# A change to a kernel

A Trainium2 kernel in raw Bass. Each change is traced through the code before it is run; then its result is given, and at the end why.

## The inputs

From the reference program:

~~~python
kernel_name = 'mk_gnn_preln_d2_gnn_r8_a943b3'
~~~

The reference program's inputs, by name, type and shape:

~~~text
x: float32 [1250, 512]
src: int32 [20000]
dst: int32 [20000]
edge_attr_64: float32 [20000, 64]
L0_gnn_W1: float32 [1088, 512]
L0_gnn_b1: float32 [512]
L0_gnn_W2: float32 [512, 512]
L0_gnn_b2: float32 [512]
L0_gnn_W3: float32 [1024, 512]
L0_gnn_b3: float32 [512]
L0_gnn_W4: float32 [512, 512]
L0_gnn_b4: float32 [512]
L0_gnn_gamma: float32 [512]
L0_gnn_beta: float32 [512]
L1_gnn_W_self: float32 [512, 512]
L1_gnn_W_neigh: float32 [512, 512]
L1_gnn_bias: float32 [512]
L1_gnn_gamma: float32 [512]
L1_gnn_beta: float32 [512]
~~~

## The kernel

This version passes the check below. Parts that the changes do not touch are left out, as marked.

~~~python
from contextlib import ExitStack
import numpy as np
import concourse.bass as bass
from concourse import mybir
F32 = mybir.dt.float32
F32R = mybir.dt.float32r
I32 = mybir.dt.int32
BF16 = mybir.dt.bfloat16
ALU = mybir.AluOpType
ACT = mybir.ActivationFunctionType
AX = mybir.AxisListType
P = 128
D = 512
C = D // P
DE = 64
N_NODES = 1250
N_EDGES = 20000
NT = -(-N_NODES // P)
NP = NT * P
NG = NT // 2
ET = -(-N_EDGES // P)
ET += ET % 2
EP = ET * P
PAIRS = ET // 2
QUADS = -(-ET // 4)
LAST_QUAD = ET - 4 * (QUADS - 1)
GW = 2 * P
LAST_BASE = NP - P
EPS = 1e-5
EXP_CAP = float(2.0 ** 30)
Z_CAP = 20.0
LN2 = float(np.log(2.0))
SET_NAME = "natural_log_exp_and_others"
W_ORDER = ["W1a", "W1b", "W3a", "W2", "W3b", "W4", "Ws", "Wn"]
W_SLOT = {"W1a": 0, "W1b": 1, "W3a": 2, "W2": 3, "W3b": 0, "W4": 1, "Ws": 2, "Wn": 3}
def build(nc, x, src_t, dst_t, dst_r, ea_t, ident_d, iota_d, w, v, out):
    assert NT % 2 == 0 and PAIRS % 2 == 1 and PAIRS >= 7 and QUADS % 2 == 0
    def scratch(name, shape, dt=F32):
        return nc.dram_tensor(name, shape, dt, kind="Internal").ap()
    tab_a = scratch("tab_a", [NP, D])
    tab_b = scratch("tab_b", [NP, D])
    tab_h = scratch("tab_h", [NP, D])
    tab_h2 = scratch("tab_h2", [NP, D])
    base_d = scratch("base_d", [1, QUADS], I32)
    span_d = scratch("span_d", [1, QUADS], I32)
    ctx = ExitStack()
    with ctx:
        top = [-(-nc.sbuf_base // 64) * 64]
        def sb(name, shape, dt=F32):
            size = int(np.prod(shape[1:])) * (2 if dt == BF16 else 4)
            t = nc.alloc_sbuf_tensor_at(name, shape, dt, offset=top[0])
            top[0] += -(-size // 64) * 64
            assert top[0] <= nc.sbuf_usable_end, (name, top[0])
            return t
        def sem(name):
            return ctx.enter_context(nc.semaphore(name))
# ... lines 57 to 69 left out
        iota = sb("iota", [P, P])
        windows = sb("windows", [P, NT])
        src_i = sb("src_i", [P, 4 * QUADS], I32)
        dst_i = sb("dst_i", [P, 4 * QUADS], I32)
        dst_f = sb("dst_f", [P, 4 * QUADS])
        dst_rel = sb("dst_rel", [P, 4 * QUADS])
        base_b = sb("base_b", [P, QUADS], I32)
        span_row = sb("span_row", [1, QUADS], I32)
        span_max = sb("span_max", [1, 1], I32)
        phase = top[0]
        w1c_raw = sb("w1c_raw", [P, D])
        b2raw = sb("b2raw", [P, D])
        b1b = sb("b1b", [P, D])
        xin = [sb(f"xin{j}", [P, D]) for j in range(2)]
        hout = [sb(f"hout{j}", [P, D]) for j in range(2)]
        hT_hi = sb("hT_hi", [P, C, GW], F32R)
        hT_lo = sb("hT_lo", [P, C, GW], F32R)
        a_sb = [sb(f"a_sb{j}", [P, D]) for j in range(2)]
        b_sb = [sb(f"b_sb{j}", [P, D]) for j in range(2)]
        dr = sb("dr", [QUADS, 4 * P], I32)
        dr_min = sb("dr_min", [QUADS, 1])
        dr_max = sb("dr_max", [QUADS, 1])
        dr_base = sb("dr_base", [QUADS, 1], I32)
        dr_span = sb("dr_span", [QUADS, 1], I32)
        bn0 = sb("bn0", [P, 2, 6])
        mv0 = sb("mv0", [P, 2, 2])
        rs0 = sb("rs0", [P, 2, 4])
        top[0] = phase
        ga = [sb(f"ga{q}", [P, 2, D]) for q in range(2)]
        gb = [sb(f"gb{q}", [P, 2, D]) for q in range(2)]
        idx_ab = [sb(f"idx_ab{q}", [P, 4], I32) for q in range(2)]
        r1 = sb("r1", [P, 2, D])
        r2 = [sb(f"r2{q}", [P, 2, D]) for q in range(2)]
        h1f = sb("h1f", [P, 2, D])
        h1_hi = [sb(f"h1_hi{q}", [P, C, GW], F32R) for q in range(2)]
        h1_lo = [sb(f"h1_lo{q}", [P, C, GW], F32R) for q in range(2)]
        ea_raw = [sb(f"ea_raw{q}", [P, GW]) for q in range(2)]
        ea_st = [sb(f"ea_st{q}", [P, GW], F32R) for q in range(2)]
        onehot = [sb(f"onehot{j}", [P, P]) for j in range(4)]
        end1 = top[0]
        top[0] = phase
        x1 = sb("x1", [P, NT, D])
        g_hi = sb("g_hi", [P, C, GW], F32R)
        g_lo = sb("g_lo", [P, C, GW], F32R)
        z3 = sb("z3", [P, 2, D])
        r3 = sb("r3", [P, 2, D])
        u_hi = sb("u_hi", [P, C, GW], F32R)
        u_lo = sb("u_lo", [P, C, GW], F32R)
        xt = [sb(f"xt{j}", [P, D]) for j in range(2)]
        ht = [sb(f"ht{j}", [P, D]) for j in range(2)]
        h2o = [sb(f"h2o{j}", [P, D]) for j in range(2)]
        bn2 = sb("bn2", [P, 2, 6])
        mv2 = sb("mv2", [P, 2, 2])
        rs2 = sb("rs2", [P, 2, 4])
        gr = [z3[:, 0, :], z3[:, 1, :], r3[:, 0, :], r3[:, 1, :]]
        idx_r = [sb(f"idx_r{h}", [P, 4], I32) for h in range(2)]
        one3 = [sb(f"one3{j}", [P, P]) for j in range(4)]
        count3 = [sb(f"count3{j}", [P, P], BF16) for j in range(4)]
        psum = ctx.enter_context(nc.psum_tensor("psum", [P, 8, D], F32))
        s_const = sem("const_in")
        s_wraw = [sem(f"w_raw_in{i}") for i in range(2)]
        s_xin = [sem(f"x_in{j}") for j in range(2)]
        s_tabh = [sem(f"h_stored{j}") for j in range(2)]
        s_taba = [sem(f"a_stored{j}") for j in range(2)]
        s_tabb = [sem(f"b_stored{j}") for j in range(2)]
        s_based = sem("base_stored")
        s_basein = sem("base_in")
        s_ga = [[sem(f"a_rows{q}{j}") for j in range(2)] for q in range(2)]
        s_gb = [[sem(f"b_rows{q}{j}") for j in range(2)] for q in range(2)]
        s_ea = [sem(f"edge_attr_in{q}") for q in range(2)]
        s_ht2 = [sem(f"node_rows_in{j}") for j in range(2)]
        s_h2st = [sem(f"h2_stored{j}") for j in range(2)]
        s_gr = [sem(f"h2_rows{j}") for j in range(4)]
        s_out = [sem(f"out_stored{j}") for j in range(2)]
        s_b2clear = sem("b2_rows_cleared")
        s_ones = sem("ones_set")
        s_ones_r = sem("ones_r_set")
        s_apart = sem("apart")
        s_b2 = sem("b2_steps")
        s_whi = sem("w_hi_ready")
        s_wlo = sem("w_lo_ready")
        s_ix = sem("index_steps")
        s_bn = sem("ln0_stats")
        s_mv = sem("ln0_moments")
        s_ln = sem("ln0_log")
        s_rstd = sem("ln0_rstd")
        s_nmr = sem("ln0_shift")
        s_h = sem("h_ready")
        s_hTp = sem("hT_in_psum")
        s_hThi = sem("hT_hi_ready")
        s_hT = sem("hT_ready")
        s_aps = sem("a_in_psum")
        s_bps = sem("b_in_psum")
        s_aev = sem("a_copied")
        s_bev = sem("b_copied")
        s_pps = sem("p_in_psum")
        s_pev = sem("p_copied")
        s_idx = sem("gather_index")
        s_eahi = sem("edge_attr_hi")
        s_east = sem("edge_attr_split")
        s_ab = sem("a_plus_b")
        s_pre1 = sem("z1_in_psum")
        s_e1, s_c1, s_q1, s_l1, s_x1 = (sem(f"mish1_{k}") for k in ("exp", "cap", "square", "log", "quotient"))
        s_h1 = sem("h1_chunks")
        s_h1hi = sem("h1_hi_ready")
        s_h1s = sem("h1_split")
        s_pre2 = sem("z2_in_psum")
        s_e2, s_c2, s_q2, s_l2, s_x2 = (sem(f"mish2_{k}") for k in ("exp", "cap", "square", "log", "quotient"))
        s_msg = sem("messages")
        s_hot = sem("onehot_ready")
        s_seg = sem("segment_in_psum")
        s_agg = sem("segment_added")
        s_edge_done = sem("agg_complete")
        s_pe_edge = sem("pe_edges_done")
        s_ghi = sem("agg_hi")
        s_gs = sem("agg_split")
        s_z3p = sem("z3_in_psum")
        s_z3 = sem("z3_ready")
# ... lines 188 to 209 left out
        s_hot3 = sem("onehot3_ready")
        s_seg3 = sem("segment3_in_psum")
        s_agg3 = sem("segment3_added")
        s_n3 = sem("neighbours_complete")
# ... lines 214 to 230 left out
        def since(eng, s, value):
            if not isinstance(value, int) or value > 0:
                eng.wait_ge(s, value)
        def over_groups(eng, body):
            body(0)
            with eng.Fori(1, NG) as g:
                body(g)
        def apart(eng):
            eng.sem_inc(s_apart, 1)
        def three_pass(pe, o, a_hi, a_lo, b_hi, b_lo, first, last):
            pe.matmul(o, a_hi, b_hi, start=first, stop=False)
            pe.matmul(o, a_hi, b_lo, start=False, stop=False)
            return pe.matmul(o, a_lo, b_hi, start=False, stop=last)
        @block.sync
        def _(sp):
            def load_w(k):
                if k >= 2:
                    sp.wait_ge(s_wlo, k - 1)
                sp.dma_start(w_raw[k % 2][:], w[W_ORDER[k]].rearrange("(c p) n -> p c n", p=P)
                             ).then_inc(s_wraw[k % 2], 16)
# ... lines 251 to 258 left out
            sp.dma_start(iota[:], iota_d[:, 0:P].partition_broadcast(P)).then_inc(s_const, 16)
            sp.dma_start(windows[:], iota_d[:, P:].partition_broadcast(P)).then_inc(s_const, 16)
            sp.dma_start(b1b[:], v["b1"].partition_broadcast(P)).then_inc(s_const, 16)
            for k in vec:
# ... lines 263 to 273 left out
            def stores(g, last):
                for j in range(2):
                    n = 2 * g + j
                    sp.wait_ge(s_h, n + 1)
                    sp.dma_start(tab_h[bass.ds(n * P, P), :], hout[j][:]).then_inc(s_tabh[j], 16)
                    if not last:
                        sp.dma_start(xin[j][:], x[bass.ds((n + 2) * P, P), :]).then_inc(s_xin[j], 16)
                for j in range(2):
# ... lines 282 to 291 left out
            sp.dma_start(span_row[:], span_d).then_inc(s_basein, 16)
            with sp.Fori(0, NG - 1) as g:
                stores(g, False)
            stores(NG - 1, True)
            def load_ea(m, c):
                p = 2 * m + c
                for half in range(2):
                    sp.dma_start(ea_raw[c % 2][half * DE:(half + 1) * DE, :],
                                 ea_t[:, bass.ds(p * GW, GW)]).then_inc(s_ea[c % 2], 16)
# ... lines 301 to 307 left out
            for k in (4, 5, 6):
                load_w(k)
            with sp.Fori(1, (PAIRS - 1) // 2) as m:
                for c in range(2):
                    sp.wait_ge(s_east, 2 * m + c - 1)
# ... lines 313 to 318 left out
            def rows_in(g):
                for j in range(2):
                    n = 2 * g + j
                    sp.dma_start(xt[j][:], x[bass.ds(n * P, P), :]).then_inc(s_ht2[j], 16)
                    sp.dma_start(ht[j][:], tab_h[bass.ds(n * P, P), :]).then_inc(s_ht2[j], 16)
            def h2_out(g):
                for j in range(2):
                    n = 2 * g + j
                    sp.wait_ge(s_h2, n + 1)
                    sp.dma_start(tab_h2[bass.ds(n * P, P), :], h2o[j][:]).then_inc(s_h2st[j], 16)
            rows_in(0)
            with sp.Fori(0, NG - 1) as g:
                h2_out(g)
                sp.wait_ge(s_x1r, 2 * g + 2)
                rows_in(g + 1)
            h2_out(NG - 1)
            with sp.Fori(0, NG) as g:
                for j in range(2):
                    n = 2 * g + j
# ... lines 338 to 343 left out
        def _(pool):
# ... lines 345 to 347 left out
            def split_w(k):
                slot = W_SLOT[W_ORDER[k]]
                pool.wait_ge(s_whi, k + 1)
                pool.tensor_tensor(w_lo[slot][:], w_raw[k % 2][:], w_hi[slot][:].bitcast(F32),
                                   ALU.subtract).then_inc(s_wlo, 1)
            for k in range(4):
                split_w(k)
            def gather(m, c):
# ... lines 356 to 359 left out
                pool.wait_ge(s_idx, 2 * p + 2)
                apart(pool)
                for j in range(2):
                    pool.indirect_dma_start(
                        out=ga[q][:, j, :], out_offset=None, in_=tab_a,
                        in_offset=bass.IndirectOffsetOnAxis(ap=idx_ab[q][:, j:j + 1], axis=0)
                    ).then_inc(s_ga[q][j], 16)
                    pool.indirect_dma_start(
                        out=gb[q][:, j, :], out_offset=None, in_=tab_b,
                        in_offset=bass.IndirectOffsetOnAxis(ap=idx_ab[q][:, 2 + j:3 + j], axis=0)
                    ).then_inc(s_gb[q][j], 16)
            for j in range(2):
                pool.wait_ge(s_tabh[j], 16 * NG)
                pool.wait_ge(s_taba[j], 16 * NG)
                pool.wait_ge(s_tabb[j], 16 * NG)
            pool.wait_ge(s_pev, NG)
            gather(0, 0)
            gather(0, 1)
            for k in (4, 5, 6):
                split_w(k)
            def h1_low(m, c):
                p = 2 * m + c
                pool.wait_ge(s_h1hi, p + 1)
                pool.tensor_tensor(h1_lo[c % 2][:], h1f[:].rearrange("p a b -> p (a b)").rearrange(
                    "p (c e) -> p c e", c=C), h1_hi[c % 2][:].bitcast(F32), ALU.subtract).then_inc(s_h1s, 1)
            def step(m, c, more=True):
                p = 2 * m + c
                if more:
                    pool.wait_ge(s_pre1, p + 1)
                    gather(m, c + 2)
                h1_low(m, c)
            with pool.Fori(0, (PAIRS - 3) // 2) as m:
                step(m, 0)
                step(m, 1)
            step((PAIRS - 3) // 2, 0)
            step((PAIRS - 3) // 2, 1, False)
            step((PAIRS - 1) // 2, 0, False)
            split_w(7)
            with pool.Fori(0, NG) as g:
                for j in range(2):
                    n = 2 * g + j
                    pool.wait_ge(s_ht2[j], 32 * g + 32)
                    pool.tensor_tensor(ht[j][:], ht[j][:], vec["b4"][:], ALU.add).then_inc(s_hb, 1)
                    pool.tensor_tensor(xt[j][:], xt[j][:], vec["beta0"][:], ALU.add).then_inc(s_xb, 1)
            for j in range(2):
                pool.wait_ge(s_h2st[j], 16 * NG)
            def gather3(quad, h, count=4, first=False):
                t = 4 * quad
                if not first:
                    pool.wait_ge(s_seg3, t - 3)
                pool.tensor_copy(idx_r[h][:, 0:count], src_i[:, bass.ds(t, count)]).then_inc(s_idx3, 1)
                for j in range(count):
                    if j == 0:
                        pool.wait_ge(s_idx3, quad + 1)
                    elif not first:
                        pool.wait_ge(s_seg3, t + j - 3)
                    apart(pool)
                    pool.indirect_dma_start(
                        out=gr[j], out_offset=None, in_=tab_h2,
                        in_offset=bass.IndirectOffsetOnAxis(ap=idx_r[h][:, j:j + 1], axis=0)).then_inc(s_gr[j], 16)
            gather3(0, 0, first=True)
            gather3(1, 1)
            with pool.Fori(1, ET // 8) as k:
                for h in range(2):
                    gather3(2 * k + h, h)
            for quad in range(ET // 8 * 2, -(-ET // 4)):
                gather3(quad, quad % 2, min(4, ET - 4 * quad))
            with pool.Fori(0, NT) as n:
                pool.tensor_tensor(x1[:, bass.ds(n, 1), :].rearrange("p a d -> p (a d)"),
                                   x1[:, bass.ds(n, 1), :].rearrange("p a d -> p (a d)"),
                                   vec["beta1"][:], ALU.add).then_inc(s_xb4, 1)
        @block.scalar
        def _(act):
            act.preload_act_table_set(SET_NAME)
            def nodes0(g):
                for j in range(2):
                    n = 2 * g + j
                    act.wait_ge(s_mv, n + 1)
                    act.activation(rs0[:, j, 0:1], mv0[:, j, 1:2], ACT.Ln, bias=EPS).then_inc(s_ln, 1)
                    act.wait_ge(s_ln, n + 1)
                    act.activation(rs0[:, j, 1:2], rs0[:, j, 0:1], ACT.Exp, scale=-0.5).then_inc(s_rstd, 1)
                    act.wait_ge(s_nmr, n + 1)
                    since(act, s_tabh[j], 16 * g)
                    act.activation(hout[j][:], xin[j][:], ACT.Relu, bias=rs0[:, j, 2:3],
                                   scale=rs0[:, j, 1:2]).then_inc(s_h, 1)
                for j in range(2):
                    n = 2 * g + j
                    act.wait_ge(s_aps, n + 1)
                    since(act, s_taba[j], 16 * g)
                    act.activation(a_sb[j][:], psum[:, 2 + j, :], ACT.Copy).then_inc(s_aev, 1)
                act.wait_ge(s_pps, g + 1)
                for c in range(C):
                    ins = act.activation(keep[:, bass.ds(g, 1), c * GW:(c + 1) * GW].rearrange("p a d -> p (a d)"),
                                         psum[:, 6 + c // 2, (c % 2) * GW:(c % 2 + 1) * GW],
                                         ACT.Identity, bias=b3col[:, c:c + 1])
                ins.then_inc(s_pev, 1)
            over_groups(act, nodes0)
            def e1(m, c):
                act.wait_ge(s_pre1, 2 * m + c + 1)
                act.activation(r1[:], psum[:, 0:2, :], ACT.Exp).then_inc(s_e1, 1)
            def sq1(m, c):
                act.wait_ge(s_c1, 2 * m + c + 1)
                act.activation(r1[:], r1[:], ACT.Square, bias=1.0).then_inc(s_q1, 1)
            def ln1(m, c):
                act.wait_ge(s_q1, 2 * m + c + 1)
                act.activation(r1[:], r1[:], ACT.Ln, bias=1.0).then_inc(s_l1, 1)
            def x1q(m, c):
                act.wait_ge(s_l1, 2 * m + c + 1)
                act.activation(r1[:], r1[:], ACT.Exp, bias=LN2, scale=-1.0).then_inc(s_x1, 1)
            def e2(m, c):
                act.wait_ge(s_pre2, 2 * (2 * m + c) + 2)
                q = c % 2
                act.activation(r2[q][:], psum[:, 2 + 2 * q:4 + 2 * q, :], ACT.Exp, scale=-1.0).then_inc(s_e2, 1)
            def sq2(m, c):
                act.wait_ge(s_c2, 2 * m + c + 1)
                act.activation(r2[c % 2][:], r2[c % 2][:], ACT.Square, bias=1.0).then_inc(s_q2, 1)
            def ln2(m, c):
                act.wait_ge(s_q2, 2 * m + c + 1)
                act.activation(r2[c % 2][:], r2[c % 2][:], ACT.Ln, bias=1.0).then_inc(s_l2, 1)
            def x2q(m, c):
                act.wait_ge(s_l2, 2 * m + c + 1)
                act.activation(r2[c % 2][:], r2[c % 2][:], ACT.Exp, bias=LN2, scale=-1.0).then_inc(s_x2, 1)
            def step(m, c):
                e1(m, c + 1)
                sq2(m, c - 1)
                sq1(m, c + 1)
                ln2(m, c - 1)
                ln1(m, c + 1)
                x1q(m, c + 1)
                x2q(m, c - 1)
                e2(m, c)
# ... lines 491 to 495 left out
            e2(0, 0)
            with act.Fori(0, (PAIRS - 3) // 2) as m:
                step(m, 1)
                step(m, 2)
# ... lines 500 to 507 left out
            def rstd(n, j, s_m, s_l, s_r, k):
                act.wait_ge(s_m, k)
                act.activation(rs2[:, j, 0:1], mv2[:, j, 1:2], ACT.Ln, bias=EPS).then_inc(s_l, 1)
                act.wait_ge(s_l, k)
                act.activation(rs2[:, j, 1:2], rs2[:, j, 0:1], ACT.Exp, scale=-0.5).then_inc(s_r, 1)
            def nodes2(g):
                act.wait_ge(s_c3, g + 1)
                act.activation(r3[:], r3[:], ACT.Exp).then_inc(s_e3, 1)
                act.wait_ge(s_e3, g + 1)
                act.activation(r3[:], r3[:], ACT.Square, bias=1.0).then_inc(s_q3, 1)
                act.wait_ge(s_q3, g + 1)
                act.activation(r3[:], r3[:], ACT.Ln, bias=1.0).then_inc(s_l3, 1)
                act.wait_ge(s_l3, g + 1)
                act.activation(r3[:], r3[:], ACT.Exp, bias=LN2, scale=-1.0).then_inc(s_x3, 1)
                for j in range(2):
                    n = 2 * g + j
# ... lines 524 to 529 left out
            over_groups(act, nodes2)
            with act.Fori(0, NG) as g:
                for j in range(2):
                    rstd(None, j, s_mv4, s_ln4, s_rstd4, 2 * g + j + 1)
        @block.vector
        def _(dve):
            dve.memset(ones_r[:].bitcast(F32), 1.0).then_inc(s_ones_r, 1)
            def split_w(k):
                slot = W_SLOT[W_ORDER[k]]
                dve.wait_ge(s_wraw[k % 2], 16 * (k // 2 + 1))
                dve.tensor_copy(w_hi[slot][:], w_raw[k % 2][:]).then_inc(s_whi, 1)
            N_CONST = 16 * (1 + 3 + 2 + 1 + len(vec) + C + 2 + 2)
            def ln0(g, j):
                n = 2 * g + j
                dve.wait_ge(s_xin[j], 16 * g + 16)
                apart(dve)
                dve.bn_stats(bn0[:, j, :], xin[j][:]).then_inc(s_bn, 1)
                dve.wait_ge(s_bn, n + 1)
                apart(dve)
                dve.bn_aggr(mv0[:, j, :], bn0[:, j, :]).then_inc(s_mv, 1)
                dve.wait_ge(s_rstd, n + 1)
                dve.wait_ge(s_mv, n + 1)
                dve.tensor_scalar(rs0[:, j, 2:3], mv0[:, j, 0:1], -1.0, rs0[:, j, 1:2],
                                  ALU.mult, ALU.mult).then_inc(s_nmr, 1)
# ... lines 554 to 575 left out
            dve.wait_ge(s_ix, 2)
            dve.tensor_scalar(dr_min[:], dr_min[:], float(LAST_BASE), None, ALU.min).then_inc(s_ix, 1)
            dve.wait_ge(s_ix, 3)
            dve.tensor_copy(dr_base[:], dr_min[:]).then_inc(s_ix, 1)
            dve.tensor_tensor(dr_span[:], dr_max[:], dr_min[:], ALU.subtract).then_inc(s_ix, 1)
            dve.tensor_copy(w1c_hi[:], w1c_raw[:]).then_inc(s_b2, 1)
            dve.tensor_scalar(b2rows[:], b2raw[:], -1.0, None, ALU.mult).then_inc(s_b2, 1)
            dve.wait_ge(s_b2, 2)
            dve.tensor_tensor(w1c_lo[:], w1c_raw[:], w1c_hi[:].bitcast(F32), ALU.subtract).then_inc(s_b2, 1)
# ... lines 585 to 598 left out
            def ea_split(m, c):
                q = c % 2
                p = 2 * m + c
                dve.wait_ge(s_ea[q], 32 * (m + c // 2) + 32)
                dve.tensor_copy(ea_st[q][:], ea_raw[q][:]).then_inc(s_eahi, 1)
                dve.wait_ge(s_eahi, p + 1)
                dve.tensor_tensor(ea_st[q][DE:P, :], ea_raw[q][DE:P, :], ea_st[q][DE:P, :].bitcast(F32),
                                  ALU.subtract).then_inc(s_east, 1)
            def ab_sum(m, c):
                q = c % 2
                for j in range(2):
                    dve.wait_ge(s_ga[q][j], 16 * (m + c // 2) + 16)
                    dve.wait_ge(s_gb[q][j], 16 * (m + c // 2) + 16)
                dve.tensor_tensor(ga[q][:], ga[q][:], gb[q][:], ALU.add).then_inc(s_ab, 1)
            def cap1(m, c):
                dve.wait_ge(s_e1, 2 * m + c + 1)
                dve.tensor_scalar(r1[:], r1[:], EXP_CAP, None, ALU.min).then_inc(s_c1, 1)
            def cap2(m, c):
                dve.wait_ge(s_e2, 2 * m + c + 1)
                dve.tensor_scalar(r2[c % 2][:], r2[c % 2][:], EXP_CAP, None, ALU.min).then_inc(s_c2, 1)
            def tail1(m, c):
                p = 2 * m + c
                dve.wait_ge(s_x1, p + 1)
                since(dve, s_h1s, p)
                for b in range(2):
                    dve.scalar_tensor_tensor(h1f[:, b, :], r1[:, b, :], 1.0, psum[:, b, :],
                                             ALU.subtract, ALU.mult).then_inc(s_h1, 1)
            def h1_high(m, c, first=False):
                p = 2 * m + c
                dve.wait_ge(s_h1, 2 * p + 2)
                if not first:
                    dve.wait_ge(s_pre2, 2 * p - 2)
                dve.tensor_copy(h1_hi[c % 2][:].rearrange("p c e -> p (c e)"),
                                h1f[:].rearrange("p a b -> p (a b)")).then_inc(s_h1hi, 1)
            def tail2(m, c):
                q = c % 2
                dve.wait_ge(s_x2, 2 * m + c + 1)
                for j in range(2):
                    dve.scalar_tensor_tensor(r2[q][:, j, :], r2[q][:, j, :], 1.0, psum[:, 2 + 2 * q + j, :],
                                             ALU.subtract, ALU.mult).then_inc(s_msg, 1)
            def edges(sorted_tiles):
                def hots(m, c):
                    p = 2 * m + c
                    for j in range(2):
                        dve.tensor_scalar(onehot[2 * (c % 2) + j][:], iota[:, 0:P],
                                          dst_rel[:, bass.ds(2 * p + j, 1)], None, ALU.is_equal).then_inc(s_hot, 1)
                def add(m, c):
                    p = 2 * m + c
                    base = dve.value_load(base_b[0:1, bass.ds(m + c // 2, 1)], min_val=0, max_val=LAST_BASE)
                    dve.wait_ge(s_seg, p + 1)
                    dve.wait_ge(s_agg, p)
                    dst = aggT[:, 0:C, bass.ds(base, P)]
                    dve.tensor_tensor(dst, dst, psum[:, 6 + c % 2, :].rearrange("p (c e) -> p c e", c=C),
                                      ALU.add).then_inc(s_agg, 1)
                def every_window(m, c):
                    p = 2 * m + c
                    for j in range(2):
                        t = 2 * p + j
                        with dve.Fori(0, NT // 2) as k:
                            for b in range(2):
                                nth = t * NT + 2 * k + b
                                dve.wait_ge(s_agg, nth + 1)
                                dve.tensor_scalar(onehot[b][:], iota[:], windows[:, bass.ds(2 * k + b, 1)],
                                                  dst_f[:, bass.ds(t, 1)], ALU.add, ALU.is_equal).then_inc(s_hot, 1)
                                dve.wait_ge(s_seg, nth + 1)
# ... lines 664 to 666 left out
                add_up = add if sorted_tiles else every_window
                def step(m, c, begun=2, last=False, ea=True, ab=True):
                    if not last:
                        cap1(m, c + 1)
                    if begun >= 2:
# ... lines 672 to 676 left out
                    if ab:
                        ab_sum(m, c + 2)
                    if not last:
                        tail1(m, c + 1)
                        h1_high(m, c + 1, begun == 0)
                    if begun >= 1:
                        tail2(m, c - 1)
                    cap2(m, c)
                if not sorted_tiles:
                    dve.sem_inc(s_agg, 1)
                cap1(0, 0)
# ... lines 688 to 703 left out
                add_up(mm, 4)
                dve.wait_ge(s_agg, PAIRS if sorted_tiles else ET * NT + 1)
            ea_split(0, 0)
            ea_split(0, 1)
# ... lines 708 to 719 left out
            split_w(7)
            dve.memset(z3[:, 0, 0:1], 0.0).then_inc(s_edge_done, 1)
            dve.wait_ge(s_edge_done, 1)
            def group2(g):
                since(dve, s_z3p, g)
                src = aggT[:, 0:C, bass.ds(g * GW, GW)]
                dve.tensor_copy(g_hi[:], src).then_inc(s_ghi, 1)
                dve.wait_ge(s_ghi, g + 1)
                dve.tensor_tensor(g_lo[:], src, g_hi[:].bitcast(F32), ALU.subtract).then_inc(s_gs, 1)
                dve.wait_ge(s_z3p, g + 1)
                dve.tensor_tensor(z3[:].rearrange("p a b -> p (a b)"),
                                  keep[:, bass.ds(g, 1), :].rearrange("p a d -> p (a d)"),
                                  psum[:, 0:2, :].rearrange("p a b -> p (a b)"), ALU.add).then_inc(s_z3, 1)
                dve.wait_ge(s_z3, g + 1)
                dve.tensor_scalar(r3[:], z3[:], Z_CAP, None, ALU.min).then_inc(s_c3, 1)
                dve.wait_ge(s_x3, g + 1)
                dve.scalar_tensor_tensor(r3[:], r3[:], 1.0, z3[:], ALU.subtract, ALU.mult).then_inc(s_u, 1)
                dve.wait_ge(s_u, g + 1)
                dve.tensor_copy(u_hi[:].rearrange("p c e -> p (c e)"),
                                r3[:].rearrange("p a b -> p (a b)")).then_inc(s_uhi, 1)
                dve.wait_ge(s_uhi, g + 1)
                dve.tensor_tensor(u_lo[:].rearrange("p c e -> p (c e)"), r3[:].rearrange("p a b -> p (a b)"),
# ... lines 742 to 774 left out
                for j in range(2):
# ... lines 776 to 778 left out
                    dve.wait_ge(s_h2T, n + 1)
                    dve.tensor_copy(u_hi[:, :, part], pt).then_inc(s_h2hi, 1)
                    dve.wait_ge(s_h2hi, n + 1)
                    dve.tensor_tensor(u_lo[:, :, part], pt, u_hi[:, :, part].bitcast(F32),
# ... lines 783 to 791 left out
            def seg3(b):
                return psum[:, 2 * b:2 * b + 2, :].rearrange("p a b -> p (a b)")[:, 0:(C + 1) * P].rearrange(
                    "p (c e) -> p c e", c=C + 1)
            def hot(t, j):
                for one in (one3, count3):
                    ins = dve.tensor_scalar(one[j][:], iota[:], dst_rel[:, bass.ds(t, 1)], None, ALU.is_equal)
                ins.then_inc(s_hot3, 1)
            def neighbours(sorted_tiles):
                if sorted_tiles:
                    def add(quad, b, count=4, more=4):
                        for j in range(4):
                            if j < more:
                                dve.wait_ge(s_seg3, 4 * quad + j + 1)
                                hot(4 * quad + j + 4, j)
                            if j == 0:
                                base = dve.value_load(base_b[0:1, bass.ds(quad, 1)], min_val=0, max_val=LAST_BASE)
                        dve.wait_ge(s_seg3, 4 * quad + count)
                        dve.wait_ge(s_agg3, quad)
                        dst = aggT[:, :, bass.ds(base, P)]
                        dve.tensor_tensor(dst, dst, seg3(b), ALU.add).then_inc(s_agg3, 1)
                    for j in range(4):
                        hot(j, j)
                    for b in range(2):
                        add(b, b)
                    with dve.Fori(1, (QUADS - 2) // 2) as k:
                        for b in range(2):
                            add(2 * k + b, b)
                    add(QUADS - 2, 0, more=LAST_QUAD)
                    add(QUADS - 1, 1, count=LAST_QUAD, more=0)
                    dve.wait_ge(s_agg3, QUADS)
                else:
                    dve.sem_inc(s_agg3, 1)
                    with dve.Fori(0, ET) as t:
                        with dve.Fori(0, NT // 2) as k:
                            for b in range(2):
                                nth = t * NT + 2 * k + b
                                dve.wait_ge(s_agg3, nth + 1)
                                for one in (one3, count3):
                                    ins = dve.tensor_scalar(one[b][:], iota[:], windows[:, bass.ds(2 * k + b, 1)],
                                                            dst_f[:, bass.ds(t, 1)], ALU.add, ALU.is_equal)
                                ins.then_inc(s_hot3, 1)
                                dve.wait_ge(s_deg, nth + 1)
                                dst = aggT[:, :, bass.ds((2 * k + b) * P, P)]
                                dve.tensor_tensor(dst, dst, seg3(b), ALU.add).then_inc(s_agg3, 1)
                    dve.wait_ge(s_agg3, ET * NT + 1)
            with dve.If(widest < P):
                neighbours(True)
            with dve.Else():
                neighbours(False)
            deg = aggT[:, C, :]
            dve.wait_ge(s_n3, 1)
            dve.tensor_scalar(deg, deg, 1.0, None, ALU.max).then_inc(s_mean, 1)
            dve.wait_ge(s_mean, 1)
            dve.reciprocal(deg, deg).then_inc(s_mean, 1)
# ... lines 846 to 849 left out
            def nodes4(g):
                part = aggT[:, 0:C, bass.ds(g * GW, GW)]
                since(dve, s_nps, 2 * g)
                dve.tensor_copy(g_hi[:], part).then_inc(s_mhi, 1)
                dve.wait_ge(s_mhi, g + 1)
                dve.tensor_tensor(g_lo[:], part, g_hi[:].bitcast(F32), ALU.subtract).then_inc(s_ms, 1)
                for j in range(2):
                    n = 2 * g + j
# ... lines 858 to 862 left out
                    dve.wait_ge(s_h4, n + 1)
                    apart(dve)
                    dve.bn_stats(bn2[:, j, :], ht[j][:]).then_inc(s_bn4, 1)
                    dve.wait_ge(s_bn4, n + 1)
                    apart(dve)
                    dve.bn_aggr(mv2[:, j, :], bn2[:, j, :]).then_inc(s_mv4, 1)
                    dve.wait_ge(s_mv4, n + 1)
# ... lines 870 to 880 left out
        def _(pe):
            def square(o, lhs_hi, lhs_lo, name, e0, first=True, last=True):
                slot = W_SLOT[name]
                for c in range(C):
                    cols = slice(e0, e0 + P)
                    mm = three_pass(pe, o, lhs_hi[:, c, cols], lhs_lo[:, c, cols], w_hi[slot][:, c, :],
                                    w_lo[slot][:, c, :], first and c == 0, last and c == C - 1)
                return mm
            def turned(bank, name, rhs_hi, rhs_lo):
                slot = W_SLOT[name]
                for f in range(C):
                    o = psum[:, bank + f // 2, (f % 2) * GW:(f % 2 + 1) * GW]
                    for c in range(C):
                        cols = slice(f * P, (f + 1) * P)
                        mm = three_pass(pe, o, w_hi[slot][:, c, cols], w_lo[slot][:, c, cols], rhs_hi[:, c, :],
                                        rhs_lo[:, c, :], c == 0, c == C - 1)
                return mm
# ... lines 898 to 922 left out
            pe.wait_ge(s_ones_r, 1)
            def z1(m, c, first=False):
                p = 2 * m + c
                q = c % 2
                pe.wait_ge(s_east, p + 1)
                pe.wait_ge(s_ab, p + 1)
                for f in range(C):
                    if not first and f % 2 == 0:
                        pe.wait_ge(s_h1, 2 * p - 1 + f // 2)
                    cols = slice(f * P, (f + 1) * P)
                    at = (f % 2) * GW
                    o = psum[:, f // 2, at:at + GW]
                    pe.matmul(o, w1c_hi[:, cols], ea_st[q][:], start=True, stop=False)
                    pe.matmul(o, w1c_lo[:, cols], ea_st[q][:], start=False, stop=False)
                    for j in range(2):
                        oj = psum[:, f // 2, at + j * P:at + (j + 1) * P]
                        mm = pe.matmul(oj, ga[q][:, j, cols], ident[:], is_transpose=True, start=False, stop=j == 1)
                mm.then_inc(s_pre1, 1)
            def z2(m, c, early=False):
                p = 2 * m + c
                q = c % 2
                slot = W_SLOT["W2"]
                pe.wait_ge(s_h1hi, p + 1)
                if not early:
                    pe.wait_ge(s_msg, 2 * p - 2)
                for j in range(2):
                    o = psum[:, 2 + 2 * q + j, :]
                    pe.matmul(o, ones_r[:], b2rows[:], start=True, stop=False)
                    for k in range(C):
                        for part in (w_hi, w_lo):
                            pe.matmul(o, h1_hi[q][:, k, j * P:(j + 1) * P], part[slot][:, k, :],
                                      start=False, stop=False)
                pe.wait_ge(s_h1s, p + 1)
                for j in range(2):
                    for k in range(C):
                        mm = pe.matmul(psum[:, 2 + 2 * q + j, :], h1_lo[q][:, k, j * P:(j + 1) * P],
                                       w_hi[slot][:, k, :], start=False, stop=k == C - 1)
                    mm.then_inc(s_pre2, 1)
            def edges(sorted_tiles):
                def sums(m, c, first=False):
                    p = 2 * m + c
                    q = c % 2
                    pe.wait_ge(s_msg, 2 * p + 2)
                    pe.wait_ge(s_hot, 2 * p + 2)
                    if not first:
                        pe.wait_ge(s_agg, p - 1)
                    for f in range(C):
                        for j in range(2):
                            mm = pe.matmul(psum[:, 6 + q, f * P:(f + 1) * P], r2[q][:, j, f * P:(f + 1) * P],
                                           onehot[2 * q + j][:], start=j == 0, stop=j == 1)
                    mm.then_inc(s_seg, 1)
                def every_window(m, c, first=False):
                    p = 2 * m + c
                    q = c % 2
                    for j in range(2):
                        t = 2 * p + j
                        pe.wait_ge(s_msg, t + 1)
                        apart(pe)
                        with pe.Fori(0, NT // 2) as k:
                            for b in range(2):
                                pe.wait_ge(s_hot, t * NT + 2 * k + b + 1)
                                for f in range(C):
                                    mm = pe.matmul(psum[:, 6 + b, f * P:(f + 1) * P],
                                                   r2[q][:, j, f * P:(f + 1) * P], onehot[b][:],
                                                   start=True, stop=True)
                                mm.then_inc(s_seg, 1)
                add_up = sums if sorted_tiles else every_window
                def step(m, c, more=True):
                    add_up(m, c - 2)
                    z2(m, c)
                    if more:
                        z1(m, c + 2)
                z1(0, 1)
                z2(0, 0, early=True)
                z1(0, 2)
                z2(0, 1, early=True)
                z1(0, 3)
                add_up(0, 0, first=True)
                z2(0, 2)
                z1(0, 4)
                mm = (PAIRS - 3) // 2
                with pe.Fori(1, mm) as m:
                    step(m, 1)
                    step(m, 2)
                step(mm, 1, more=False)
                step(mm, 2, more=False)
                add_up(mm, 1)
                add_up(mm, 2)
            z1(0, 0, first=True)
            pe.wait_ge(s_ix, 6)
            widest = pe.value_load(span_max[:], min_val=0, max_val=NP)
            with pe.If(widest < P):
                edges(True)
            with pe.Else():
                edges(False)
            pe.sem_inc(s_pe_edge, 1)
            pe.wait_ge(s_wlo, 5)
            def nodes2(g):
                pe.wait_ge(s_gs, g + 1)
                since(pe, s_z3, g)
                turned(0, "W3b", g_hi, g_lo).then_inc(s_z3p, 1)
                pe.wait_ge(s_us, g + 1)
                pe.wait_ge(s_wlo, 6)
                for j in range(2):
                    since(pe, s_y, 2 * g)
                    square(psum[:, 2 + j, :], u_hi, u_lo, "W4", j * P).then_inc(s_o4, 1)
                for j in range(2):
                    pe.wait_ge(s_h2, 2 * g + j + 1)
                    since(pe, s_h2s, 2 * g)
                    for c in range(C):
                        tr = pe.transpose(psum[:, 4 + j, c * P:(c + 1) * P], h2o[j][:, c * P:(c + 1) * P], ident[:])
                    tr.then_inc(s_h2T, 1)
                pe.wait_ge(s_wlo, 7)
                for j in range(2):
                    pe.wait_ge(s_h2s, 2 * g + j + 1)
                    since(pe, s_q, 2 * g)
                    square(psum[:, 6 + j, :], u_hi, u_lo, "Ws", j * P).then_inc(s_qps, 1)
            over_groups(pe, nodes2)
            def sum3(j, hot, b, first=True, last=True):
                for f in range(C):
                    pe.matmul(psum[:, 2 * b, f * P:(f + 1) * P], gr[j][:, f * P:(f + 1) * P], one3[hot][:],
                              start=first and f == 0, stop=last and f == C - 1)
                return pe.matmul(psum[:, 2 * b + 1, 0:P], ones_b[:], count3[hot][:], start=first, stop=last)
            pe.wait_ge(s_q, NT)
            def quad3(quad, b, count=4, early=False):
                if not early:
                    pe.wait_ge(s_agg3, quad - 1)
                for j in range(count):
                    pe.wait_ge(s_gr[j], 16 * (quad + 1))
                    pe.wait_ge(s_hot3, 4 * quad + j + 1)
                    sum3(j, j, b, j == 0, j == count - 1).then_inc(s_seg3, 1)
            def neighbours(sorted_tiles):
                if sorted_tiles:
                    for b in range(2):
                        quad3(b, b, early=True)
                    with pe.Fori(1, (QUADS - 2) // 2) as k:
                        for b in range(2):
                            quad3(2 * k + b, b)
                    quad3(QUADS - 2, 0)
                    quad3(QUADS - 1, 1, LAST_QUAD)
                else:
                    def windows(t, j, use):
                        pe.wait_ge(s_gr[j], 16 * use)
                        apart(pe)
                        with pe.Fori(0, NT // 2) as k:
                            for b in range(2):
                                pe.wait_ge(s_hot3, t * NT + 2 * k + b + 1)
                                sum3(j, b, b).then_inc(s_deg, 1)
                        pe.wait_ge(s_deg, t * NT + NT)
                        pe.sem_inc(s_seg3, 1)
                    with pe.Fori(0, ET // 4) as k:
                        for j in range(4):
                            windows(4 * k + j, j, k + 1)
                    for j in range(ET % 4):
                        windows(ET // 4 * 4 + j, j, ET // 4 + 1)
            with pe.If(widest < P):
                neighbours(True)
            with pe.Else():
                neighbours(False)
            pe.sem_inc(s_n3, 1)
            pe.wait_ge(s_wlo, 8)
            def nodes4(g):
                pe.wait_ge(s_ms, g + 1)
                for j in range(2):
                    since(pe, s_h4, 2 * g)
                    square(psum[:, 4 + j, :], g_hi, g_lo, "Wn", j * P).then_inc(s_nps, 1)
            over_groups(pe, nodes4)
def kernel(x, src, dst, edge_attr_64, L0_gnn_W1, L0_gnn_b1, L0_gnn_W2, L0_gnn_b2, L0_gnn_W3, L0_gnn_b3,
           L0_gnn_W4, L0_gnn_b4, L0_gnn_gamma, L0_gnn_beta, L1_gnn_W_self, L1_gnn_W_neigh, L1_gnn_bias,
           L1_gnn_gamma, L1_gnn_beta):
    import concourse.bacc as bacc
    from concourse.bass_utils import run_bass_kernel_spmd
    W1, W3 = np.asarray(L0_gnn_W1), np.asarray(L0_gnn_W3)
    row = lambda a: np.ascontiguousarray(np.asarray(a).reshape(1, -1))
    pad_edges = QUADS * 4 * P - N_EDGES
    src_p = np.concatenate([np.asarray(src), np.zeros(pad_edges, np.int32)])
    dst_p = np.concatenate([np.asarray(dst), np.full(pad_edges, N_NODES, np.int32)])
    ea = np.concatenate([np.asarray(edge_attr_64), np.zeros((EP - N_EDGES, DE), np.float32)])
    arrays = {
        "x": np.concatenate([np.asarray(x), np.zeros((NP - N_NODES, D), np.float32)]),
        "src_t": np.ascontiguousarray(src_p.reshape(4 * QUADS, P).T),
        "dst_t": np.ascontiguousarray(dst_p.reshape(4 * QUADS, P).T),
        "dst_r": np.ascontiguousarray(dst_p.reshape(QUADS, 4 * P)),
        "ea_t": np.ascontiguousarray(ea.T),
        "ident_d": np.eye(P, dtype=np.float32),
        "iota_d": np.concatenate([np.arange(P), P * np.arange(NT)]).astype(np.float32).reshape(1, -1),
    }
    weights = {
        "W1a": W1[0:D], "W1b": W1[D:2 * D], "W1c": W1[2 * D:], "W2": L0_gnn_W2, "W3a": W3[0:D], "W3b": W3[D:],
        "W4": L0_gnn_W4, "Ws": np.asarray(L1_gnn_W_self).T, "Wn": np.asarray(L1_gnn_W_neigh).T,
    }
    vectors = {
        "b1": L0_gnn_b1, "b2": L0_gnn_b2, "b3": L0_gnn_b3, "b4": L0_gnn_b4, "gamma0": L0_gnn_gamma,
        "beta0": L0_gnn_beta, "bias1": L1_gnn_bias, "gamma1": L1_gnn_gamma, "beta1": L1_gnn_beta,
    }
    arrays.update({f"w_{k}": np.ascontiguousarray(a) for k, a in weights.items()})
    arrays.update({f"v_{k}": row(a) for k, a in vectors.items()})
    nc = bacc.Bacc("TRN2", target_bir_lowering=False, num_devices=1)
    aps = {k: nc.dram_tensor(k, a.shape, mybir.dt.from_np(a.dtype), kind="ExternalInput").ap()
           for k, a in arrays.items()}
    out = nc.dram_tensor("out", [NP, D], F32, kind="ExternalOutput").ap()
# ... lines 1124 to 1128 left out
~~~

## The check

Each version is built for the chip and then run in the instruction-level simulator with its race detector on. The run must end, and the outputs must be finite and agree with the reference within bounds. A version can fail by a data race, a semaphore race, a deadlock, NaN or inf, wrong values, a read of memory that it has not written, or a refusal by the build. The simulator fills memory that was never written with NaN and refuses most reads of bytes that still belong to an earlier tile.

## Change 1, to the kernel above

~~~diff
--- before.py
+++ after.py
@@ -121,7 +121,9 @@
         bn2 = sb("bn2", [P, 2, 6])
         mv2 = sb("mv2", [P, 2, 2])
         rs2 = sb("rs2", [P, 2, 4])
-        gr = [z3[:, 0, :], z3[:, 1, :], r3[:, 0, :], r3[:, 1, :]]
+        gr = [a[:, j, :] for a in (z3, r3) for j in range(2)]
+        gr += [a[:].bitcast(F32).rearrange("p c e -> p (c e)")[:, j * D:(j + 1) * D]
+               for a in (u_hi, u_lo) for j in range(2)]
         idx_r = [sb(f"idx_r{h}", [P, 4], I32) for h in range(2)]
         one3 = [sb(f"one3{j}", [P, P]) for j in range(4)]
         count3 = [sb(f"count3{j}", [P, P], BF16) for j in range(4)]
@@ -139,7 +141,7 @@
         s_ea = [sem(f"edge_attr_in{q}") for q in range(2)]
         s_ht2 = [sem(f"node_rows_in{j}") for j in range(2)]
         s_h2st = [sem(f"h2_stored{j}") for j in range(2)]
-        s_gr = [sem(f"h2_rows{j}") for j in range(4)]
+        s_gr = [sem(f"h2_rows{j}") for j in range(8)]
         s_out = [sem(f"out_stored{j}") for j in range(2)]
         s_b2clear = sem("b2_rows_cleared")
         s_ones = sem("ones_set")
@@ -406,19 +408,17 @@
             def gather3(quad, h, count=4, first=False):
                 t = 4 * quad
                 if not first:
-                    pool.wait_ge(s_seg3, t - 3)
+                    pool.wait_ge(s_seg3, t - 4)
                 pool.tensor_copy(idx_r[h][:, 0:count], src_i[:, bass.ds(t, count)]).then_inc(s_idx3, 1)
                 for j in range(count):
                     if j == 0:
                         pool.wait_ge(s_idx3, quad + 1)
-                    elif not first:
-                        pool.wait_ge(s_seg3, t + j - 3)
-                    apart(pool)
+                        apart(pool)
                     pool.indirect_dma_start(
-                        out=gr[j], out_offset=None, in_=tab_h2,
-                        in_offset=bass.IndirectOffsetOnAxis(ap=idx_r[h][:, j:j + 1], axis=0)).then_inc(s_gr[j], 16)
+                        out=gr[4 * h + j], out_offset=None, in_=tab_h2,
+                        in_offset=bass.IndirectOffsetOnAxis(ap=idx_r[h][:, j:j + 1], axis=0)).then_inc(s_gr[4 * h + j], 16)
             gather3(0, 0, first=True)
-            gather3(1, 1)
+            gather3(1, 1, first=True)
             with pool.Fori(1, ET // 8) as k:
                 for h in range(2):
                     gather3(2 * k + h, h)
@@ -1044,22 +1044,23 @@
                               start=first and f == 0, stop=last and f == C - 1)
                 return pe.matmul(psum[:, 2 * b + 1, 0:P], ones_b[:], count3[hot][:], start=first, stop=last)
             pe.wait_ge(s_q, NT)
-            def quad3(quad, b, count=4, early=False):
+            def quad3(use, b, count=4, early=False):
+                quad = 2 * use + b
                 if not early:
                     pe.wait_ge(s_agg3, quad - 1)
                 for j in range(count):
-                    pe.wait_ge(s_gr[j], 16 * (quad + 1))
+                    pe.wait_ge(s_gr[4 * b + j], 16 * (use + 1))
                     pe.wait_ge(s_hot3, 4 * quad + j + 1)
-                    sum3(j, j, b, j == 0, j == count - 1).then_inc(s_seg3, 1)
+                    sum3(4 * b + j, j, b, j == 0, j == count - 1).then_inc(s_seg3, 1)
             def neighbours(sorted_tiles):
                 if sorted_tiles:
                     for b in range(2):
-                        quad3(b, b, early=True)
+                        quad3(0, b, early=True)
                     with pe.Fori(1, (QUADS - 2) // 2) as k:
                         for b in range(2):
-                            quad3(2 * k + b, b)
-                    quad3(QUADS - 2, 0)
-                    quad3(QUADS - 1, 1, LAST_QUAD)
+                            quad3(k, b)
+                    quad3((QUADS - 2) // 2, 0)
+                    quad3((QUADS - 2) // 2, 1, LAST_QUAD)
                 else:
                     def windows(t, j, use):
                         pe.wait_ge(s_gr[j], 16 * use)
@@ -1070,11 +1071,11 @@
                                 sum3(j, b, b).then_inc(s_deg, 1)
                         pe.wait_ge(s_deg, t * NT + NT)
                         pe.sem_inc(s_seg3, 1)
-                    with pe.Fori(0, ET // 4) as k:
-                        for j in range(4):
-                            windows(4 * k + j, j, k + 1)
-                    for j in range(ET % 4):
-                        windows(ET // 4 * 4 + j, j, ET // 4 + 1)
+                    with pe.Fori(0, ET // 8) as k:
+                        for j in range(8):
+                            windows(8 * k + j, j, k + 1)
+                    for j in range(ET % 8):
+                        windows(ET // 8 * 8 + j, j, ET // 8 + 1)
             with pe.If(widest < P):
                 neighbours(True)
             with pe.Else():
~~~

### Trace

1. The hunks in order.
   - Hunk 1: `gr` grows from four to eight row buffers. Entries 0 to 3 are the halves of `z3` and `r3` as before. Entries 4 to 7 are halves of `u_hi` and `u_lo`, bitcast to F32.
   - Hunk 2: `s_gr` grows from four semaphores to eight.
   - Hunk 3: in `gather3` the first wait becomes `s_seg3, t - 4`, the per-tile waits for j >= 1 go, `apart` stays only for j == 0, and the target is `gr[4 * h + j]`. Quad 1 is now called with `first=True`.
   - Hunk 4: `quad3` takes `use`, sets `quad = 2 * use + b`, and reads `gr[4 * b + j]`.
   - Hunk 5: the unsorted branch cycles through eight buffers instead of four.

2. Constants. N_EDGES = 20000 gives 157 tiles, made even: ET = 158. QUADS = 40, LAST_QUAD = 158 - 156 = 2, ET // 8 = 19, NT = 10, NG = 5.

3. Are the new views legal? `u_hi` is `[P, C, GW]` with C = 4 and GW = 256, so 1024 words per partition; `[:, j * D:(j + 1) * D]` with D = 512 covers 0..511 and 512..1023, contiguous. `bitcast(F32)` keeps the 4-byte element, so the `sum3` operands are F32 on both sides, as with `z3`. No SBUF is added. Four more semaphores are allocated; the names printed stay well below the 256 that the Trainium skill states for a core. That closes.

4. Steady-state counts, sorted branch. The gather of quad 2 (t = 8, h = 0) rewrites `gr[0..3]`, last read by quad 0, tiles 0..3. Its wait is `s_seg3 >= 4`, and `sum3(...).then_inc(s_seg3, 1)` reaches 4 after tile 3. Middle: quad 21, t = 84, wait 80; quad 19 ends with tile 79, count 80. Last: quad 39, t = 156, count = min(4, 2) = 2, wait 152; quad 37 ends with tile 151, count 152. So the deleted per-tile waits are covered by the one before the copy. The index buffer `idx_r[h]` is reused at the same distance of two quads, and its gathers have landed by then, since tile sums wait on `s_gr`.

5. Readers' counts. `quad3(use, b)` waits `s_gr[4 * b + j] >= 16 * (use + 1)`. use = 0 waits 16; k = 10 waits 176, the eleventh gather into that slot; use = 19 gives quads 38 and 39 and waits 320, the twentieth. For quad 39 only slots 4 and 5 are gathered and count = 2 reads only those. Does one `s_gr` ever hold two flying DMAs? The next gather to a slot waits on sums that already waited for the former, so no.

6. Pool loop. `pool.Fori(1, 19)` covers quads 2..37; the tail `range(38, 40)` covers 38 with h = 0 and 39 with h = 1. Every quad has one gather into half quad % 2, matching `b`. Can a cycle form? Quads 0 and 1 are issued without a wait on `s_seg3`, and quad q needs only sums of quad q - 2. No deadlock.

7. Unsorted branch. Tile t uses slot t % 8: 19 trips of eight, then slots 0..5. Tile 157 is quad 39, j = 1, slot 5, agreeing with 157 % 8 = 5. The use value 20 gives 320, as in step 5. `pe.sem_inc(s_seg3, 1)` comes after `s_deg` reaches the tile's matmul count, so a count of t - 4 still means the tile is consumed. This closes.

8. First trips: who last touches the new buffers before quad 1? Group 4 of `nodes2` on the PE does, in order: W4 squares from `u_hi, u_lo`; then `pe.wait_ge(s_h2, 2 * g + j + 1)` and transposes of `h2o[j]` with `s_h2T`; then `pe.wait_ge(s_h2s, 2 * g + j + 1)` and `square(psum[:, 6 + j, :], u_hi, u_lo, "Ws", j * P).then_inc(s_qps, 1)`. In between, the vector engine executes `dve.wait_ge(s_h2T, n + 1)` and `dve.tensor_copy(u_hi[:, :, part], pt)`, then the `u_lo` subtraction. So both `u_hi` and `u_lo` are written and read again after the last `h2` is ready.

9. What does Pool wait for before `gather3(1, 1, first=True)`? `pool.wait_ge(s_h2st[j], 16 * NG)` for both j, then `s_idx3 >= 1` and `>= 2`, raised by its own copies. `s_h2st` is raised by `sp.dma_start(tab_h2[...], h2o[j][:])`, issued after `sp.wait_ge(s_h2, n + 1)`. That store says `h2o` is finished and stored. It says nothing about the transposes, the vector split or the Ws matmuls, which hang from the same `s_h2` on a separate branch.

10. Is there another edge? The old call `gather3(1, 1)` had t = 4 and waited `s_seg3 >= 1`, and the PE reaches its first `s_seg3` only past `pe.wait_ge(s_q, NT)`, after the group code. With `first=True` no wait on `s_seg3`, `s_q`, `s_qps` or `s_h2s` precedes the gather. Pool's stretch after `split_w(7)` up to this call is printed whole: its other waits are on `s_ht2` up to 32 * 5, met by loads issued after group 3's `s_x1r`. None follows the last group's split.

11. Do slots 0 to 3 have the same problem? `z3` and `r3` of group 4 are last read by `scalar_tensor_tensor` and by the `u_hi`/`u_lo` split that feeds W4, and `h2` descends from W4. So `s_h2st` at 80 covers them; only slots 4 to 7 are exposed.

12. Does queue order rescue it? Quad 0's four gathers go out first, but the engines are independent processors ordered only by semaphores, as the Trainium skill states in its architecture overview. A delay is no order. Slot 4 covers columns 0..511 of `u_hi`, which is chunks 0 and 1, both halves of the group; the write meets the vector copies for n = 8 and 9 and the PE's Ws reads.

13. Weighing. Steady state, counts and views hold. The fault is the first gather into `u_hi`/`u_lo` (quad 1), which nothing orders against group 4's split writes and Ws reads. Both `If` branches on the PE come later, so it is independent of the data. Wrong values could follow if the gather lands early, but the detector should flag the unordered accesses first. Lines left out of the scalar and vector node code cannot add a Pool wait. The forecast is a data race.

Verdict before the run: it fails with a data race (chance of passing: 4 in 100).

### Result

The version failed with a data race.

~~~text
RaceCondition: Single-core race (core 0)
WRITE(u_hi_131) without proper synchronization with prior op READ(u_hi_131) which is PE instruction #4968, but this WRITE is only synchronized with PE instructions through #4958. The current op is SDMA packets on SWDGE queue 0 (qPoolDynamic) engines 0,1,2,3,4,5,6,7,8,9,10,11,12,13,14,15 (#320 on engine 0).
Prior Instruction I-5012 :  PE Matmult out=[dt.float32@psum_set+3072:[[4096, 128], [1, 512]]] in=[dt.float32r@w_lo2_55_set:[[2048, 128], [1, 512]], dt.float32r@u_hi_131_set:[[1024, 128], [1, 128]]] start_tensor_calc=False stop_tensor_calc=False tile_size=(128, 128) tile_position=(0, 0) 
Current Instruction I-595 :  PL DMACopy out=[dt.float32@u_hi_131_set:[[1024, 128], [1, 512]]] in=[dt.float32@tab_h2_set:[[512, 1280], [1, 512]], dt.int32@idx_r1_143_set:[[4, 128], [1, 1]], R[Pool_last_index_593]] queue=qPoolDynamic mode=Copy oob_is_err=True cce_op=AluOpType.bypass single_packet=False ant_dge_precooked=False  update:S[h2_rows4]+=16
~~~

## Trying a fix

Steps 9, 10 and 13 found this fault. The message's WRITE is quad 1's gather on `h2_rows4`, into `u_hi`; the READ, PE #4968, is a Ws matmul into bank 6 (offset 3072). The gather is synchronized with PE only through #4958.

~~~diff
--- before.py
+++ after.py
@@ -419,4 +419,5 @@
                         in_offset=bass.IndirectOffsetOnAxis(ap=idx_r[h][:, j:j + 1], axis=0)).then_inc(s_gr[4 * h + j], 16)
             gather3(0, 0, first=True)
+            pool.wait_ge(s_qps, NT)
             gather3(1, 1, first=True)
             with pool.Fori(1, ET // 8) as k:
~~~

The Ws squares raise `s_qps` twice in each of five groups, so `NT` = 10 is met only after the last reads of `u_hi` and `u_lo`. Those squares wait on `s_h2s`, which likely follows the vector split, so its writes are covered too. Quad 0 still goes out early, and group 4 needs nothing that Pool issues later, so no cycle appears. The left-out semaphore lines are a small risk; a pass is expected. Chance of passing: 92 in 100.

The patched version passed the check.

The run confirms that the wait closes the race and that no deadlock follows; the patched version was not run on a chip. It cures the fault: no printed wait of Pool gave that order in change 1. It gives up the overlap of quad 1's gathers with group 4's `Ws` squares; quad 0 keeps its early start. A wait on `s_q` for `NT` would likely also do, but the lines that raise `s_q` are left out and this was not run. Only the branch chosen by `widest` ran.

## Why change 1 failed

The deciding rule: a buffer may be rewritten only when something orders the write after the buffer's last readers and writers. Before the change `gr` lay only in `z3` and `r3`, and quad 1 waited on `s_seg3`, behind the PE's `pe.wait_ge(s_q, NT)`. Results on a chip could be wrong: the Trainium skill says engines run in parallel, ordered only by semaphores, so an early gather would overwrite `Ws` operands (not run).

The trace in hindsight. The forecast was right, by the right cause. Steps 8 to 10 decided it. Step 11's claim that `h2` descends from W4 rested partly on left-out lines; the patched version, whose quad 0 still gathers into `z3` and `r3` behind `s_h2st` alone, supports it, as it does the counts of steps 4 to 7 on the branch that ran. Step 12 also named the vector copies as racing; the message reports only the PE read. The wait on `s_qps` should cover those copies too, through `s_h2s`; the line that raises `s_h2s` is left out, but the patched run reported no race.

To carry over. When a change writes into borrowed buffers or drops a wait, list every last reader and writer of each buffer concerned, and check that the remaining waits together descend from all of them, not only from a sibling branch of the same semaphore.
